# A change to a kernel

A Trainium2 kernel in Tile for eight cores. Each change is traced through the code before it is run; then its result is given, and at the end why.

## The inputs

From the reference program:

~~~python
kernel_name = 'mk_seq_postln_d1_jaxref_r4_859797'
~~~

The reference program's inputs, by name, type and shape, before any split over the cores:

~~~text
L0_attn_x: bfloat16 [2, 1024, 512]
L0_attn_Wq: bfloat16 [512, 512]
L0_attn_bq: bfloat16 [512]
L0_attn_Wk: bfloat16 [128, 512]
L0_attn_bk: bfloat16 [128]
L0_attn_Wv: bfloat16 [128, 512]
L0_attn_bv: bfloat16 [128]
L0_attn_Wo: bfloat16 [512, 512]
L0_attn_bo: bfloat16 [512]
L0_ffn_gate_w: bfloat16 [1408, 512]
L0_ffn_up_w: bfloat16 [1408, 512]
L0_ffn_down_w: bfloat16 [512, 1408]
L0_ffn_gate_s: bfloat16 [1408]
L0_ffn_up_s: bfloat16 [1408]
L0_ffn_down_s: bfloat16 [512]
~~~

## The kernel

This version passes the check below.

~~~python
from collections import deque
import numpy as np
import concourse.bass as bass
import concourse.tile as tile
from concourse import mybir
F32 = mybir.dt.float32
BF = mybir.dt.bfloat16
FH = mybir.dt.float16
U32 = mybir.dt.uint32
I32 = mybir.dt.int32
AF = mybir.ActivationFunctionType
OP = mybir.AluOpType
AX = mybir.AxisListType
P = 128
D = 512
INTER = 1408
NI = INTER // P
SEQ = 1024
QW = 0.4
def input_shard_spec():
    return {"L0_attn_x": ("core_a", None, None)}
def _tables():
    inv = 1.0 / 10000.0 ** (np.arange(0, 16, 2, dtype=np.float32) / np.float32(16))
    ang = np.arange(SEQ, dtype=np.float32)[:, None] * inv[None, :].astype(np.float32)
    c = np.concatenate([np.cos(ang), np.cos(ang)], -1)
    s = np.concatenate([-np.sin(ang), np.sin(ang)], -1)
    cs = np.stack([c, s], 1).astype(np.float32)
    return np.ascontiguousarray(cs.reshape(8, P, 32).transpose(1, 0, 2))
def kernel(tc, ins, outs):
    nc = tc.nc
    x = ins["L0_attn_x"]
    out = outs[0]
    rope_d = nc.inline_tensor(_tables(), name="rope_tab")
    id_d = nc.inline_tensor(np.eye(P, dtype=np.float16), name="ident_tab")
    blk = nc.scalar.partition_id() % 4
    from contextlib import ExitStack
    with ExitStack() as es, nc.allow_low_precision(reason="bf16 and fp16 operands"), nc.allow_non_contiguous_dma(reason="broadcast rows"):
        con = es.enter_context(tc.sbuf_pool(name="con", bufs=1))
        wk = es.enter_context(tc.sbuf_pool(name="wk", bufs=2))
        pp = es.enter_context(tc.sbuf_pool(name="pp", bufs=8))
        ps_s = es.enter_context(tc.psum_pool(name="ps_s", bufs=1))
        ps_o = es.enter_context(tc.psum_pool(name="ps_o", bufs=1))
        ps_m = es.enter_context(tc.psum_pool(name="ps_m", bufs=3))
        wkT = con.tile([P, 4, 128], BF, name="wkT")
        wvT = con.tile([P, 4, 128], BF, name="wvT")
        wqT = con.tile([P, 4, D], BF, name="wqT")
        woT = con.tile([P, 4, D], BF, name="woT")
        gT = con.tile([P, 4, INTER], BF, name="gT")
        uT = con.tile([P, 4, INTER], BF, name="uT")
        dT = con.tile([P, NI, D], BF, name="dT")
        xT = [con.tile([P, 4, 512], BF, name=f"xT{j}") for j in range(2)]
        xoT = [con.tile([P, 4, P], BF, name=f"xoT{t}") for t in range(2)]
        xown = [con.tile([P, D], BF, name=f"xown{t}") for t in range(2)]
        xob = [con.tile([P, D], BF, name=f"xob{t}") for t in range(2)]
        csq = con.tile([P, 2, 2, 16], F32, name="csq")
        cs = con.tile([P, 8, 2, 16], F32, name="cs")
        idh = con.tile([P, P], FH, name="idh")
        idb = con.tile([P, P], BF, name="idb")
        brow = con.tile([P, 768], BF, name="brow")
        bo_b = con.tile([P, D], BF, name="bo_b")
        zero = con.tile([P, P], BF, name="zero")
        ones = con.tile([P, P], BF, name="ones")
        warm = con.tile([P, 512], BF, name="warm")
        gs_b = con.tile([P, INTER], BF, name="gs_b")
        us_b = con.tile([P, INTER], BF, name="us_b")
        ds_b = con.tile([P, D], BF, name="ds_b")
        dsh = con.tile([P, D], BF, name="dsh")
        Kn = [con.tile([P, 4, 2, 4, 32], FH, name=f"Kn{u}") for u in range(2)]
        Vn = [con.tile([P, 4, 8, 32], BF, name=f"Vn{u}") for u in range(2)]
        Qn = [con.tile([P, 2, 4, 4, 32], FH, name=f"Qn{t}") for t in range(2)]
        Qt = [con.tile([P, 2, 4, 32], FH, name=f"Qt{t}") for t in range(2)]
        KT = [con.tile([P, 2, 256], FH, name=f"KT{u}") for u in range(4)]
        QT = [[con.tile([P, 4, P], FH, name=f"QT{t}{g}") for g in range(2)] for t in range(2)]
        SUM = con.tile([P, 2, 2, 16], F32, name="SUM")
        onat = [con.tile([P, D], BF, name=f"onat{t}") for t in range(2)]
        n2 = [con.tile([P, 32], F32, name=f"n2_{t}") for t in range(2)]
        top = [con.tile([P, 1], F32, name=f"top_{t}") for t in range(2)]
        oh = [con.tile([P, 32], F32, name=f"oh_{t}") for t in range(2)]
        noh = [con.tile([P, 32], F32, name=f"noh_{t}") for t in range(2)]
        otop = [con.tile([P, D], BF, name=f"otop{t}") for t in range(2)]
        res = [con.tile([P, D], BF, name=f"res{t}") for t in range(2)]
        ms = es.enter_context(tc.manual_schedule())
        xr = x[0].rearrange("(n p) d -> n p d", p=P)
        nc.sync.dma_start_transpose(wqT[:], ins["L0_attn_Wq"][:, :])
        nc.gpsimd.dma_start(idh[:], id_d[:, :])
        nc.scalar.dma_start(xown[0][:], xr[bass.ds(blk * 2, 1), :, :].rearrange("a p d -> p (a d)"))
        nc.sync.dma_start_transpose(wkT[:], ins["L0_attn_Wk"][:, :])
        nc.scalar.dma_start(csq[:].rearrange("p t c d -> p (t c d)"), rope_d[:, bass.ds(blk * 2, 2), :].rearrange("p t f -> p (t f)"))
        nc.sync.dma_start_transpose(xT[0][:], x[0, 0:512, :])
        nc.scalar.dma_start(cs[:].rearrange("p a b c -> p (a b c)"), rope_d.rearrange("p t f -> p (t f)"))
        nc.sync.dma_start_transpose(wvT[:], ins["L0_attn_Wv"][:, :])
        nc.sync.dma_start_transpose(xT[1][:], x[0, 512:1024, :])
        nc.scalar.dma_start(xown[1][:], xr[bass.ds(blk * 2 + 1, 1), :, :].rearrange("a p d -> p (a d)"))
        nc.gpsimd.memset(brow[:], 0.0)
        nc.gpsimd.dma_start(brow[0:1, 0:512], ins["L0_attn_bq"][:].unsqueeze(0))
        nc.gpsimd.dma_start(brow[0:1, 512:640], ins["L0_attn_bk"][:].unsqueeze(0))
        nc.gpsimd.dma_start(brow[0:1, 640:768], ins["L0_attn_bv"][:].unsqueeze(0))
        nc.sync.dma_start_transpose(gT[:], ins["L0_ffn_gate_w"][:, :])
        nc.sync.dma_start(gs_b[:], ins["L0_ffn_gate_s"][:].unsqueeze(0).to_broadcast([P, INTER]))
        nc.sync.dma_start_transpose(uT[:], ins["L0_ffn_up_w"][:, :])
        nc.sync.dma_start(us_b[:], ins["L0_ffn_up_s"][:].unsqueeze(0).to_broadcast([P, INTER]))
        nc.sync.dma_start_transpose(dT[:], ins["L0_ffn_down_w"][:, :])
        nc.sync.dma_start(ds_b[:], ins["L0_ffn_down_s"][:].unsqueeze(0).to_broadcast([P, D]))
        nc.sync.dma_start(bo_b[:], ins["L0_attn_bo"][:].unsqueeze(0).to_broadcast([P, D]))
        nc.sync.dma_start_transpose(woT[:], ins["L0_attn_Wo"][:, :])
        nc.vector.memset(warm[:], 1.0)
        nc.vector.memset(ones[:], 0.0)
        nc.vector.memset(ones[0:1, :], 1.0)
        nc.vector.memset(zero[:], 0.0)
        nc.vector.memset(Kn[0][:], 0.0)
        nc.vector.memset(Kn[0][:, :, :, :, 16:17], 1.0)
        nc.vector.memset(Qn[0][:], 0.0)
        nc.gpsimd.memset(Vn[0][:], 1.0)
        nc.gpsimd.memset(Kn[1][:], 0.0)
        nc.gpsimd.memset(Kn[1][:, :, :, :, 16:17], 1.0)
        nc.gpsimd.memset(Vn[1][:], 1.0)
        nc.gpsimd.memset(Qt[0][:], 0.0)
        nc.gpsimd.memset(Qn[1][:], 0.0)
        nc.gpsimd.memset(Qt[1][:], 0.0)
        junk = wk.tile([P, 1], BF, name="junk")
        nc.scalar.activation(junk[:], warm[:, 0:1], AF.Exp)
        cols = [0]
        def mm(out, lhsT, rhs, start, stop, **kw):
            n = 1
            for d in rhs.shape[1:]:
                n *= d
            cols[0] += n
            nc.tensor.matmul(out, lhsT=lhsT, rhs=rhs, start=start, stop=stop, **kw)
        def tr(out, in_, ident):
            cols[0] += P
            nc.tensor.transpose(out, in_, ident)
        def kv_mm(u, ps, h, tiles=(0, 1, 2, 3)):
            w = wkT if h == 0 else wvT
            for i in tiles:
                for kt in range(4):
                    mm(ps[:, i, :], xT[u][:, kt, i * P : (i + 1) * P], w[:, kt, :], kt == 0, False)
                mm(ps[:, i, :], ones[:], brow[:, 512 + h * 128 : 640 + h * 128], False, True)
        def v_copy(u, ps, eng):
            eng(Vn[u][:, :, :, 0:16], ps[:].rearrange("p t (h d) -> p t h d", d=16))
        def k_rope(u, ps):
            kin = ps[:].rearrange("p t (h d) -> p t h d", d=16)
            ct = cs[:, 4 * u : 4 * u + 4]
            t1 = wk.tile([P, 4, 8, 16], FH, name="t1")
            t2 = wk.tile([P, 4, 8, 16], FH, name="t2")
            nc.vector.tensor_tensor(t2[:, :, :, 0:8], kin[:, :, :, 8:16], ct[:, :, 1, 0:8].unsqueeze(2).to_broadcast([P, 4, 8, 8]), OP.mult)
            nc.vector.tensor_tensor(t2[:, :, :, 8:16], kin[:, :, :, 0:8], ct[:, :, 1, 8:16].unsqueeze(2).to_broadcast([P, 4, 8, 8]), OP.mult)
            nc.vector.tensor_tensor(t1[:], kin, ct[:, :, 0].unsqueeze(2).to_broadcast([P, 4, 8, 16]), OP.mult)
            return t1, t2
        def k_add(u, t1, t2):
            kout = Kn[u][:].rearrange("p t g j d -> p t (g j) d")[:, :, :, 0:16]
            nc.vector.tensor_tensor(kout, t1[:], t2[:], OP.add)
        def k_tr(u, pt):
            for i in range(4):
                for gg in range(2):
                    tr(pt[:, i // 2, gg, i % 2, :], Kn[u][:, i, gg].rearrange("p j d -> p (j d)"), idh[:])
        def k_copy(u, pt, eng):
            eng(KT[u][:].rearrange("p g (t k) -> p g t k", k=P), pt[:, u % 2])
        def x_tr(t, pt):
            for kt in range(4):
                tr(pt[:, kt, :], xown[t][:, kt * P : (kt + 1) * P], idb[:])
            nc.vector.tensor_copy(xoT[t][:], pt)
        def q_mm(t, ps, ks=(0, 1, 2, 3)):
            for kt in ks:
                mm(ps, xoT[t][:, kt, :], wqT[:, kt, :], (kt == 0), False)
            if 3 in ks:
                mm(ps, ones[:], brow[:, 0:512], False, True)
        def q_rope(t, ps):
            qin = ps.rearrange("p (h d) -> p h d", d=16)
            t1 = wk.tile([P, 32, 16], FH, name="tq1")
            t2 = wk.tile([P, 32, 16], FH, name="tq2")
            nc.vector.tensor_tensor(t1[:], qin, csq[:, t, 0].unsqueeze(1).to_broadcast([P, 32, 16]), OP.mult)
            nc.vector.tensor_tensor(t2[:, :, 0:8], qin[:, :, 8:16], csq[:, t, 1, 0:8].unsqueeze(1).to_broadcast([P, 32, 8]), OP.mult)
            nc.vector.tensor_tensor(t2[:, :, 8:16], qin[:, :, 0:8], csq[:, t, 1, 8:16].unsqueeze(1).to_broadcast([P, 32, 8]), OP.mult)
            for gg in range(2):
                a = t1[:, gg * 16 : (gg + 1) * 16].rearrange("p (j r) d -> p j r d", r=4)
                b = t2[:, gg * 16 : (gg + 1) * 16].rearrange("p (j r) d -> p j r d", r=4)
                o = Qn[t][:, gg].rearrange("p r j d -> p j r d")[:, :, :, 0:16]
                nc.vector.tensor_tensor(o, a, b, OP.add)
        def qheads(t):
            return Qn[t][:].rearrange("p g r j d -> p (g r j) d")
        def q_norm(t, sq):
            nc.vector.tensor_reduce(n2[t][:], sq[:], AX.X, OP.add)
            nc.vector.tensor_reduce(top[t][:], n2[t][:], AX.X, OP.max)
        def q_shift(t):
            ohm = wk.tile([P, 32], F32, name="ohm")
            nc.vector.tensor_scalar(ohm[:], n2[t][:], top[t][:], -30000.0, OP.is_ge, OP.mult)
            b = wk.tile([P, 32], F32, name="sb")
            nc.vector.scalar_tensor_tensor(b[:], n2[t][:], -QW, ohm[:], OP.mult, OP.add)
            nc.vector.tensor_scalar(qheads(t)[:, :, 16:17], b[:].unsqueeze(2), -60000.0, None, OP.max)
        def q_tr(t, gg, pt):
            for r in range(4):
                tr(pt[:, r, :], Qn[t][:, gg, r].rearrange("p j d -> p (j d)"), idh[:])
        def q_copy(t, gg, pt, eng):
            eng(QT[t][gg][:], pt)
        def scores(m, h):
            t, gg, c = m // 16, (m // 8) % 2, m % 8
            s = ps_s.tile([P, 2, 512], F32, tag="sa" if h == 0 else "sb", name="pss")
            for i in range(2):
                j = 2 * h + i
                nc.tensor.matmul(
                    s[:, i, :],
                    lhsT=KT[c // 2][32 * j : 32 * j + 32, gg, (c % 2) * P : (c % 2 + 1) * P],
                    rhs=QT[t][gg][32 * j : 32 * j + 32].rearrange("p r q -> p (r q)"),
                    start=True, stop=True,
                )
            e = pp.tile([P, 2, 512], BF, tag="e", name="e")
            nc.scalar.activation(e[:], s[:], AF.Exp, scale=0.25)
            return e
        otile = {}
        obs = {}
        ready = [False, False]
        def get_o(m):
            if m // 8 not in otile:
                otile[m // 8] = ps_o.tile([P, 512], F32, tag="o", name="pso")
            return otile[m // 8]
        def pv(m, ea, eb):
            gg, c = (m // 8) % 2, m % 8
            o = get_o(m)
            for j in range(4):
                e = ea if j < 2 else eb
                nc.tensor.matmul(
                    o[32 * j : 32 * j + 32, :],
                    lhsT=Vn[c // 4][:, c % 4, gg * 4 + j, :],
                    rhs=e[:, j % 2, :],
                    start=(c == 0), stop=(c == 7), tile_position=(0, 32 * j), skip_group_check=True,
                )
        def gen_kv():
            pk1 = ps_m.tile([P, 4, 128], F32, tag="m", name="psk1")
            kv_mm(1, pk1, 0, (0, 1))
            yield 0
            kv_mm(1, pk1, 0, (2, 3))
            k_add(1, *k_rope(1, pk1))
            yield 0
            pv1 = ps_m.tile([P, 4, 128], F32, tag="m", name="psv1")
            kv_mm(1, pv1, 1, (0, 1))
            yield 0
            kv_mm(1, pv1, 1, (2, 3))
            yield 0
            pt = ps_m.tile([P, 2, 2, 2, P], FH, tag="m", name="pskt1")
            k_tr(1, pt)
            k_copy(2, pt, nc.vector.tensor_copy)
            k_copy(3, pt, nc.vector.tensor_copy)
            v_copy(1, pv1, nc.vector.tensor_copy)
            yield 0
        def gen_topscore(t, out):
            nc.vector.tensor_scalar(oh[t][:], n2[t][:], top[t][:], None, OP.is_ge)
            q = qheads(t)[:, :, 0:16]
            qm = wk.tile([P, 2, 4, 4, 16], FH, name="qm")
            nc.vector.tensor_tensor(qm[:].rearrange("p g r j d -> p (g r j) d"), q, oh[t][:].unsqueeze(2).to_broadcast([P, 32, 16]), OP.mult)
            for gg in range(2):
                nc.vector.tensor_reduce(Qt[t][:, gg, :, 0:16], qm[:, gg].rearrange("p r j d -> p j d r"), AX.X, OP.add)
            yield -5
            pt = ps_m.tile([P, 2, P], FH, tag="m", name="pstop")
            for gg in range(2):
                tr(pt[:, gg, :], Qt[t][:, gg].rearrange("p j d -> p (j d)"), idh[:])
            qtt = wk.tile([P, 2, P], FH, name="qtt")
            nc.vector.tensor_copy(qtt[:], pt[:])
            yield 1
            mx = wk.tile([P, 2], F32, name="mx")
            for h in range(2):
                ps = ps_m.tile([P, 512], F32, tag="m", name=f"pstops{h}")
                out.append(ps)
                for i in range(2):
                    for gg in range(2):
                        mm(ps[:, i * 256 : (i + 1) * 256], qtt[:, gg, :], KT[2 * h + i][:, gg, :], (gg == 0), (gg == 1))
                nc.vector.tensor_reduce(mx[:, h : h + 1], ps[:], AX.X, OP.max)
                yield 0
            out.append(mx)
        def gen_q1():
            pt = ps_m.tile([P, 4, P], BF, tag="m", name="psx1")
            x_tr(1, pt[:])
            yield 1
            ps = ps_m.tile([P, D], F32, tag="m", name="psq")
            q_mm(1, ps[:], (0, 1))
            yield 0
            q_mm(1, ps[:], (2, 3))
            q_rope(1, ps[:])
            q = qheads(1)[:, :, 0:16]
            sq = wk.tile([P, 32, 16], BF, name="sq1")
            nc.vector.tensor_tensor(sq[:], q, q, OP.mult)
            q_norm(1, sq)
            out = []
            yield from gen_topscore(1, out)
            mx = out[2]
            mt = wk.tile([P, 1], F32, name="mt")
            nc.vector.tensor_tensor(mt[:], mx[:, 0:1], mx[:, 1:2], OP.max)
            a = wk.tile([P, 32], F32, name="sa")
            nc.vector.tensor_scalar(a[:], n2[1][:], QW, None, OP.mult)
            b = wk.tile([P, 32], F32, name="sb")
            nc.vector.scalar_tensor_tensor(b[:], a[:], mt[:], oh[1][:], OP.subtract, OP.mult)
            nc.vector.tensor_tensor(qheads(1)[:, :, 16:17], b[:].unsqueeze(2), a[:].unsqueeze(2), OP.subtract)
            yield -3
            for gg in range(2):
                pt = ps_m.tile([P, 4, P], FH, tag="m", name="psqt")
                q_tr(1, gg, pt)
                q_copy(1, gg, pt[:], nc.vector.tensor_copy)
                yield 0
            ready[1] = True
        def gen_top0():
            t = 0
            nc.vector.tensor_scalar(noh[t][:], n2[t][:], top[t][:], None, OP.is_lt)
            out = []
            yield from gen_topscore(t, out)
            mx = out[2]
            nm = wk.tile([P, 1], F32, name="nm")
            nc.vector.tensor_scalar(nm[:], mx[:, 0:1], mx[:, 1:2], -0.25, OP.max, OP.mult)
            yield -2
            et = wk.tile([P, 2, 512], BF, name="et")
            for h in range(2):
                nc.scalar.activation(et[:, h, :], out[h][:], AF.Exp, bias=nm[:], scale=0.25)
            yield -3
            pt = ps_m.tile([P, 8, P], BF, tag="m", name="pset")
            for c in range(8):
                tr(pt[:, c, :], et[:, c // 4, (c % 4) * P : (c % 4 + 1) * P], idb[:])
            eT = wk.tile([P, 8, P], BF, name="eT")
            nc.vector.tensor_copy(eT[:], pt[:])
            yield 1
            po = ps_m.tile([P, 8, 17], F32, tag="m", name="psot")
            for c in range(8):
                mm(po[:], eT[:, c, :], Vn[c // 4][:, c % 4, :, 0:17], (c == 0), (c == 7))
                if c == 3:
                    yield 0
            rt = wk.tile([P, 8], F32, name="rt")
            nc.vector.reciprocal(rt[:], po[:, :, 16])
            ot = wk.tile([P, 8, 16], BF, name="ot")
            nc.vector.tensor_tensor(ot[:], po[:, :, 0:16], rt[:].unsqueeze(2).to_broadcast([P, 8, 16]), OP.mult)
            for gg in range(2):
                a = ot[:, gg * 4 : gg * 4 + 4].unsqueeze(2).to_broadcast([P, 4, 4, 16])
                w = oh[t][:, gg * 16 : gg * 16 + 16].rearrange("p (r j) -> p j r", r=4).unsqueeze(3).to_broadcast([P, 4, 4, 16])
                nc.vector.tensor_tensor(otop[t][:, gg * 256 : (gg + 1) * 256].rearrange("p (j r d) -> p j r d", r=4, d=16), a, w, OP.mult)
            ready[0] = True
            yield 0
        def gen_fin(t, gg):
            ob = obs[t * 2 + gg]
            yield -2
            while t == 0 and not ready[0]:
                yield None
            pt = ps_m.tile([P, 4, 4, 32], BF, tag="m", name="psob")
            for r in range(4):
                tr(pt[:, r].rearrange("p j d -> p (j d)"), ob[:, r * P : (r + 1) * P], idb[:])
            nc.vector.tensor_copy(SUM[:, t, gg, :].rearrange("p (r j) -> p r j", r=4), pt[:, :, :, 16])
            rec = wk.tile([P, 16], F32, name="rec")
            nc.vector.tensor_scalar(rec[:], SUM[:, t, gg, :], 1e-35, None, OP.max)
            nc.vector.reciprocal(rec[:], rec[:])
            if t == 0:
                nc.vector.tensor_tensor(rec[:], rec[:], noh[t][:, gg * 16 : gg * 16 + 16], OP.mult)
            ov_ = onat[t][:, gg * 256 : (gg + 1) * 256]
            nc.vector.tensor_tensor(
                ov_.rearrange("p (j r d) -> p r j d", r=4, d=16), pt[:, :, :, 0:16],
                rec[:].rearrange("p (r j) -> p r j", r=4).unsqueeze(3).to_broadcast([P, 4, 4, 16]), OP.mult)
            if t == 0:
                nc.vector.tensor_tensor(ov_, ov_, otop[t][:, gg * 256 : (gg + 1) * 256], OP.add)
            yield 0
        def rsqrt(v):
            b = wk.tile([P, 1], U32, name="rs_b")
            nc.vector.tensor_scalar(b[:], v.bitcast(U32), 1, None, OP.logical_shift_right)
            y = wk.tile([P, 1], F32, name="rs_y")
            nc.vector.tensor_scalar(y[:].bitcast(I32), b[:].bitcast(I32), -1.0, float(0x5F3759DF), OP.mult, OP.add)
            for _ in range(2):
                a = wk.tile([P, 1], F32, name="rs_a")
                nc.vector.tensor_scalar(a[:], y[:], y[:], v, OP.mult, OP.mult)
                nc.vector.tensor_scalar(a[:], a[:], -0.5, 1.5, OP.mult, OP.add)
                y2 = wk.tile([P, 1], F32, name="rs_y")
                nc.vector.tensor_scalar(y2[:], y[:], a[:], None, OP.mult)
                y = y2
            return y
        def lnorm(dst, z):
            st = wk.tile([P, 6], F32, name="st")
            nc.vector.bn_stats(st[:], z)
            mv = wk.tile([P, 2], F32, name="mv")
            nc.vector.bn_aggr(mv[:], st[:])
            v = wk.tile([P, 1], F32, name="v")
            nc.vector.tensor_scalar(v[:], mv[:, 1:2], 1e-5, None, OP.add)
            y = rsqrt(v[:])
            nc.vector.tensor_scalar(dst, z, mv[:, 0:1], y[:], OP.subtract, OP.mult)
        def trans4(dst, src):
            pt = ps_m.tile([P, 4, P], BF, tag="m", name="pst4")
            for kt in range(4):
                tr(pt[:, kt, :], src[:, kt * P : (kt + 1) * P], idb[:])
            nc.vector.tensor_copy(dst, pt[:])
        def gen_post(t):
            oT = wk.tile([P, 4, P], BF, name="oT")
            trans4(oT[:], onat[t])
            yield 1
            ps = ps_m.tile([P, D], F32, tag="m", name="psy")
            for kt in range(4):
                mm(ps[:], oT[:, kt, :], woT[:, kt, :], (kt == 0), (kt == 3))
                if kt == 1:
                    yield 0
            z = wk.tile([P, D], F32, name="z")
            nc.vector.tensor_tensor(z[:], ps[:], xob[t][:], OP.add)
            x1 = wk.tile([P, D], BF, name="x1")
            lnorm(x1[:], z[:])
            yield 6
            x1T = wk.tile([P, 4, P], BF, name="x1T")
            trans4(x1T[:], x1)
            yield 1
            hT = wk.tile([P, NI, P], BF, name="hT")
            cnt = 0
            for i0 in range(0, NI, 4):
                n = min(4, NI - i0)
                pg = ps_m.tile([P, 4, P], F32, tag="m", name="psg")
                pu = ps_m.tile([P, 4, P], F32, tag="m", name="psu")
                for (pw, w) in ((pg, gT), (pu, uT)):
                    for i in range(n):
                        for kt in range(4):
                            mm(pw[:, i, :], w[:, kt, (i0 + i) * P : (i0 + i + 1) * P], x1T[:, kt, :], (kt == 0), (kt == 3))
                            if kt % 2 == 1:
                                yield 0
                        if True:
                            if pw is pu and i == 0:
                                th = wk.tile([P, 4, P], F32, name="th")
                                nc.scalar.activation(th[:, 0:n], pg[:, 0:n], AF.Tanh, scale=0.5)
                                sg = wk.tile([P, 4, P], F32, name="sg")
                                nc.vector.scalar_tensor_tensor(sg[:, 0:n], th[:, 0:n], 1.0, pg[:, 0:n], OP.add, OP.mult)
                            if pw is pu and i == n - 1:
                                nc.vector.tensor_tensor(hT[:, i0 : i0 + n, :], sg[:, 0:n], pu[:, 0:n], OP.mult)
            pf = ps_m.tile([P, D], F32, tag="m", name="psf")
            for i in range(NI):
                mm(pf[:], hT[:, i, :], dT[:, i, :], (i == 0), (i == NI - 1))
                yield 0
            z2 = wk.tile([P, D], F32, name="z")
            nc.vector.tensor_tensor(z2[:], pf[:], x1[:], OP.add)
            lnorm(res[t][:], z2[:])
            yield 0
        def folds():
            for t in range(2):
                nc.gpsimd.tensor_tensor(xob[t][:], xown[t][:], bo_b[:], OP.add)
            for kt in range(4):
                nc.gpsimd.tensor_tensor(gT[:, kt, :], gT[:, kt, :], gs_b[:], OP.mult)
            for kt in range(4):
                nc.gpsimd.tensor_tensor(uT[:, kt, :], uT[:, kt, :], us_b[:], OP.mult)
            nc.gpsimd.tensor_scalar(dsh[:], ds_b[:], 0.5, None, OP.mult)
            for i in range(NI):
                nc.gpsimd.tensor_tensor(dT[:, i, :], dT[:, i, :], dsh[:], OP.mult)
        nc.vector.tensor_copy(idb[:], idh[:])
        wt = ps_s.tile([P, 2, 512], F32, tag="sa", name="pswarm")
        def dummy(n):
            for _ in range(n):
                nc.tensor.matmul(wt[:, 1, :], lhsT=zero[:], rhs=warm[:], start=True, stop=True)
        dummy(8)
        ptx = ps_m.tile([P, 4, P], BF, tag="m", name="psx0")
        x_tr(0, ptx[:])
        dummy(2)
        psq = ps_o.tile([P, D], F32, tag="o", name="psq0")
        q_mm(0, psq[:])
        q_rope(0, psq[:])
        sq0 = wk.tile([P, 32, 16], BF, name="sq0")
        nc.scalar.activation(sq0[:], qheads(0)[:, :, 0:16], AF.Square)
        dummy(4)
        pk0 = ps_m.tile([P, 4, 128], F32, tag="m", name="psk0")
        kv_mm(0, pk0, 0)
        tk0 = k_rope(0, pk0)
        pv0 = ps_m.tile([P, 4, 128], F32, tag="m", name="psv0")
        kv_mm(0, pv0, 1)
        v_copy(0, pv0, nc.scalar.copy)
        nc.vector.tensor_reduce(n2[0][:], sq0[:], AX.X, OP.add)
        k_add(0, *tk0)
        nc.vector.tensor_reduce(top[0][:], n2[0][:], AX.X, OP.max)
        q_shift(0)
        dummy(4)
        ptk = ps_m.tile([P, 2, 2, 2, P], FH, tag="m", name="pskt0")
        k_tr(0, ptk)
        k_copy(0, ptk, nc.scalar.copy)
        ptq = ps_s.tile([P, 4, P], FH, tag="sb", name="psqt0")
        q_tr(0, 0, ptq)
        q_copy(0, 0, ptq[:], nc.scalar.copy)
        ptq1 = ps_o.tile([P, 4, P], FH, tag="o", name="psqt1")
        q_tr(0, 1, ptq1)
        q_copy(0, 1, ptq1[:], nc.vector.tensor_copy)
        k_copy(1, ptk, nc.vector.tensor_copy)
        folds()
        lanes = []
        def slot():
            for l in list(lanes):
                if l[1] == 0:
                    n = next(l[0], "end")
                    if n == "end":
                        lanes.remove(l)
                        continue
                    if n is None:
                        continue
                    l[1] = n if n >= 0 else -1 - n
                    return True
            return False
        def window(m, want=700, least=768):
            for l in lanes:
                if l[1] > 0:
                    l[1] -= 1
            c0 = cols[0]
            while cols[0] - c0 < want and slot():
                pass
            short = least - (cols[0] - c0)
            if short > 0:
                o = get_o(m)
                first = not started.get(m // 8)
                while short > 0:
                    n = min(512, max(short, 128))
                    nc.tensor.matmul(o[:, 0:n], lhsT=zero[:], rhs=warm[:, 0:n], start=first, stop=first, skip_group_check=True)
                    short -= n
        def chain(*gs):
            for g in gs:
                yield from g
        started = {}
        lanes.append([chain(gen_kv(), gen_top0()), 0])
        lanes.append([gen_q1(), 10])
        es_ = {}
        es_[0] = (scores(0, 0), scores(0, 1))
        for m in range(32):
            if m % 2 == 1 or m < 2:
                window(m)
            if m + 1 < 32:
                na = scores(m + 1, 0)
            window(m)
            if m + 1 < 32:
                es_[m + 1] = (na, scores(m + 1, 1))
            if m % 2 == 1:
                for mm_ in (m - 1, m):
                    pv(mm_, *es_.pop(mm_))
                started[m // 8] = True
            if m % 8 == 7:
                t, gg = m // 16, (m // 8) % 2
                ob = wk.tile([P, 512], BF, name="ob")
                nc.vector.tensor_copy(ob[:], otile[m // 8][:])
                obs[m // 8] = ob
                if gg == 0:
                    lanes.append([gen_fin(t, gg), 0])
                else:
                    lanes.append([chain(gen_fin(t, gg), gen_post(t)), 0])
        while lanes:
            for l in lanes:
                l[1] = 0
            slot()
        gath = con.tile([P, 8, 2 * D], BF, name="gath")
        mine = con.tile([P, 2 * D], BF, name="mine")
        for t in range(2):
            nc.vector.tensor_copy(mine[:, t * D : (t + 1) * D], res[t][:])
        from concourse.kernels.custom_comms.mesh import tile_mesh_allgather_device
        tile_mesh_allgather_device(tc, gath[:], mine[:], "R p f -> S p R f", replica_groups=[list(range(8))])
        ov = out.rearrange("b (c t p) d -> p (b c) t d", t=2, p=P)
        for r in range(8):
            nc.sync.dma_start(ov[:, r], gath[:, r, :].rearrange("p (t d) -> p t d", t=2))
~~~

## The check

Each version is built for the chip and then run in the instruction-level simulator with its race detector on. The run must end, and the outputs must be finite and agree with the reference within bounds. A version can fail by a data race, a semaphore race, a deadlock, NaN or inf, wrong values, a read of memory that it has not written, or a refusal by the build. The simulator fills memory that was never written with NaN and refuses most reads of bytes that still belong to an earlier tile. Tile gives a tile its slot at its first write; tiles of one tag take their slots in the order in which the code first writes them, while other ready work may be reordered; a deadlock over slots is found when the kernel is built.

## Change 1, to the kernel above

~~~diff
--- before.py
+++ after.py
@@ -249,7 +249,7 @@
             nc.vector.tensor_tensor(qm[:].rearrange("p g r j d -> p (g r j) d"), q, oh[t][:].unsqueeze(2).to_broadcast([P, 32, 16]), OP.mult)
             for gg in range(2):
                 nc.vector.tensor_reduce(Qt[t][:, gg, :, 0:16], qm[:, gg].rearrange("p r j d -> p j d r"), AX.X, OP.add)
-            yield -5
+            yield -6
             pt = ps_m.tile([P, 2, P], FH, tag="m", name="pstop")
             for gg in range(2):
                 tr(pt[:, gg, :], Qt[t][:, gg].rearrange("p j d -> p (j d)"), idh[:])
@@ -314,7 +314,7 @@
                 tr(pt[:, c, :], et[:, c // 4, (c % 4) * P : (c % 4 + 1) * P], idb[:])
             eT = wk.tile([P, 8, P], BF, name="eT")
             nc.vector.tensor_copy(eT[:], pt[:])
-            yield 1
+            yield 5
             po = ps_m.tile([P, 8, 17], F32, tag="m", name="psot")
             for c in range(8):
                 mm(po[:], eT[:, c, :], Vn[c // 4][:, c % 4, :, 0:17], (c == 0), (c == 7))
~~~

### Trace

1. The diff, in order.
   - Hunk 1, `gen_topscore`: `yield -5` becomes `yield -6`. It delays the `pstop` transposes (PSUM tag "m") and everything after them in both lanes that run this generator, `gen_top0` and `gen_q1`.
   - Hunk 2, `gen_top0`: `yield 1` becomes `yield 5`. It delays the `psot` matmuls, `otop[0]` and `ready[0]`. No shape, tag or operand changes.

2. Meaning of the numbers. `l[1] = n if n >= 0 else -1 - n`: -5 gives 4, -6 gives 5, and the second hunk goes from 1 to 5. Each `window` first lowers every positive counter by one, then calls `slot()` until 700 columns are issued or it finds no lane at 0 that can go on. `slot` tries lanes in list order. Windows by m: W1-2 (m=0), W3-4 (1), W5 (2), W6-7 (3), W8 (4), W9-10 (5), W11 (6), W12-13 (7), W14 (8), W15-16 (9), W17 (10), W18-19 (11), W20 (12), W21-22 (13), W23 (14), W24-25 (15).

3. Early part, lane A = `chain(gen_kv(), gen_top0())`, lane B = `gen_q1` at 10. W1 to W4 issue 1280 columns of `kv_mm` each, and W5 the K transposes (1024). KT[2] exists before `scores(4, 0)` at m=3, as hunk 1 acts later. In W6, A enters `gen_topscore(0)` and stops at 5; B is at 4.

4. Changed run to m=8.
   - W10: A 1, B 0; B does `x_tr` (512) and sets 1.
   - W11: A `pstop` (256), sets 1; B `q_mm` (0,1), 1024.
   - W12: A `pstops0`, 1024. W13: A `pstops1`, 1024. B is starved in both.
   - W14: A `nm`, yield -2 sets 1; B `q_mm` (2,3) plus bias, 1536, then rope, norm and the first part of topscore, yield -6 sets 5.

5. Question: does tag "m" with `bufs=3` overflow here? After W13 it holds pstops0, pstops1 and B's psq, three tiles. The next code on A adds none, and B finishes reading psq in W14 before its `pstop`. `gen_fin(0, 0)` takes no tile until `ready[0]`. No fourth tile is demanded before a release in code order; closed.

6. Changed run from m=9.
   - W15: A 0, `et` exponentials, yield -3 sets 2; B 4.
   - W16: A 1, B 3. W17: A 0, `pset` (1024), yield 5; B 2.
   - W18: A 4, B 1. W19: A 3, B 0: B `pstop`, sets 1.
   - W20: A 2, B 0: B `pstops0`, 1024. W21: A 1, B `pstops1`, 1024.
   - W22: A 0 and first in the list: 4 x 136 = 544 columns, then another 544, `ready[0] = True`. The total 1088 ends the window, so B, also at 0, is not reached.
   - W23 (m=14): A ends; B computes `mt`, the shifts, and `yield -3` sets 2. `gen_fin(0, 0)` runs.
   - W24 (m=15): B 1, nothing. W25: B 0, `q_tr(1, 0, pt)` and `q_copy(1, 0, ...)`.

7. Question: is QT[1][0] written before its first reader? At m=15 the code runs `window(m)` (W24), then `na = scores(m + 1, 0)`, then `window(m)` (W25). `scores(16, 0)` has t = 1, gg = 0 and reads `QT[t][gg][32 * j : 32 * j + 32]`. The sole writer, `q_copy` in `gen_q1`, is issued in W25, after that read. Nothing clears QT earlier. A dependency tracked from code order can only make the later write wait for this read, so the matmul takes bytes never written.

8. The same count with the old numbers: B sets 4 in W14, `pstop` W18, pstops0 W19, pstops1 W20, yield -3 in W21, zero in W23 (m=14). There QT[1][0] precedes `scores(16, 0)` by one window. Hunk 1 costs one window and the starved W22, caused by the later `psot`, costs another; the reader is passed.

9. Remaining place: `ob` has two slots in `wk`; the first is read in W23, well before the third copy at m=23. This closes.

10. Weighing: the read of QT[1][0] ahead of its only writer is fixed by the code order under `manual_schedule` and met on every schedule that respects the tracked accesses. The forecast is a read of unwritten memory; NaN in the scores would be its consequence.

Verdict before the run: it reads memory that it has not written, or goes out of bounds (chance of passing: 4 in 100).

### Result

The version read memory that it had not written, or went out of bounds.

~~~text
concourse.bass_interp.WorkerFailure: Worker process crashed during simulation: 1 (exit code 1), 2 (exit code 1), 3 (exit code 1), 4 (exit code 1), 5 (exit code 1), 6 (exit code 1), 7 (exit code 1), 8 (exit code 1)
Worker 1 raised RuntimeError: Attempt to read data for sbuf tensor QT10_156 (id: 48) accessed memory that's uninitialized
(The other workers' errors are in this exception's `raised`, and on stderr.)
~~~

## Trying a fix

Step 7 found it: the message's `QT10_156` is `QT[1][0]`, read by `scores(16, 0)` between W24 and W25, with `q_copy` only in W25. The repair must bring that copy into W24; `gen_q1`'s own `yield -3` supplies the window while both changed delays stay.

~~~diff
--- before.py
+++ after.py
@@ -290,5 +290,5 @@
             nc.vector.scalar_tensor_tensor(b[:], a[:], mt[:], oh[1][:], OP.subtract, OP.mult)
             nc.vector.tensor_tensor(qheads(1)[:, :, 16:17], b[:].unsqueeze(2), a[:].unsqueeze(2), OP.subtract)
-            yield -3
+            yield -2
             for gg in range(2):
                 pt = ps_m.tile([P, 4, P], FH, tag="m", name="psqt")
~~~

In W23 the counter becomes 1, so it reaches 0 in W24. The first `q_tr` issues 512 columns, under 700, so the second follows there too, and both halves of QT[1] precede `scores(16, 0)`. The `psob` of `gen_fin(0, 0)` is already read in W23, and the two `psqt` tiles fit the three slots of tag "m". The lanes after m=15 are unchanged. The copies then fall in the last window before the reader, so a miscount is the main risk. Chance of passing: 93 in 100.

The patched version passed the check.

The run confirms that the read of `QT[1][0]` now finds written bytes and that slots and values hold; the patched version was not run on a chip. The patch cures the fault. Both delays of change 1 stay; one window between the shifts and their transposes is given up. By the count the copies fall in the last window before the reader. `yield -1` at the same place would put them in window 23, untested.

## Why change 1 failed

The rule is from the code: `slot` chooses what is issued when, and nothing checks `ready[1]` before `scores`, so a later write cannot feed an earlier read. Before the change only the window counts protected this reader, with the copy issued in window 23 (m=14). A chip would be harmed too: those scores would use whatever the tile's bytes held (not run).

The trace in hindsight. The forecast was right, by the real cause. Step 7 decided it, resting on the count in step 6; step 8 gave the margin, and all three hold. Step 7's words on the later write waiting for the read lean on tracking from code order; the failing run's message agrees. No second fault was named, and the pass of the patched version shows none. Steps 5 and 9 are on the slots of tag "m" and `ob`. A deadlock over slots is found when the kernel is built, and the failing version was built and reached the simulator, which agrees with them; so does the patched version, which ran to the end with both delays kept.

To carry over. When a `yield` count changes in a hand-scheduled generator, replay the windows with lane order and the column quota, and check that each tile's writer is issued before the fixed call that first reads it; an earlier window of the same trip is enough, as in the patch. Count also the windows in which a lane earlier in the list starves a later one.
